# A change to a kernel

A Trainium2 kernel in raw Bass. Each change is traced through the code before it is run; then its result is given, and at the end why.

## The inputs

The reference program's inputs, by name, type and shape:

~~~text
L0_attn_x: float32 [8, 1024, 256]
L0_attn_w_qkv: float32 [768, 256]
L0_attn_w_proj: float32 [256, 256]
L0_attn_b_proj: float32 [256]
L0_ffn_gate_w: float32 [16, 256]
L0_ffn_gate_b: float32 [16]
L0_ffn_We1: float32 [16, 256, 128]
L0_ffn_be1: float32 [16, 128]
L0_ffn_We2: float32 [16, 128, 256]
L0_ffn_be2: float32 [16, 256]
L0_ffn_We3: float32 [16, 256, 128]
L0_ffn_be3: float32 [16, 128]
L0_ffn_ws1: float32 [256, 256]
L0_ffn_bs1: float32 [256]
L0_ffn_ws2: float32 [256, 256]
L0_ffn_bs2: float32 [256]
L0_ffn_ws3: float32 [256, 256]
L0_ffn_bs3: float32 [256]
~~~

## The kernel

This version passes the check below. Parts that the changes do not touch are left out, as marked.

~~~python
from contextlib import ExitStack
import numpy as np
import concourse.bass as bass
from concourse import mybir
FP32, BF16 = mybir.dt.float32, mybir.dt.bfloat16
I32, U32 = mybir.dt.int32, mybir.dt.uint32
ALU, ACT, AX = mybir.AluOpType, mybir.ActivationFunctionType, mybir.AxisListType
P = 128
BATCHES, SEQ, C = 8, 1024, 256
TOKENS = BATCHES * SEQ
NT = SEQ // P
KC = C // P
E, GROUPS, INTER = 16, 4, 128
PER_GROUP = E // GROUPS
SHARED = 2 * INTER
HALF = SEQ // 2
HEADS, HD = 16, 16
CH = P // HD
LN_EPS = 1e-5
EPS = float(np.finfo(np.float32).eps)
ROW = C + 5
REGION = TOKENS + P
TILES = 2 * TOKENS // P + E
SPARE = E * REGION
SPARE_TILES = TILES - 2 * TOKENS // P
XG_ROWS = SPARE + SPARE_TILES * P
TQ = P * 2
BE2, BS2 = 0, E * C
BPROJ = BS2 + C
NBIAS = BPROJ + C
SLOTS = 8
YSLOTS = 3
RB = 3
XS = 3
PIECES = 2
FSLOTS = 6
PIECE = NT * C // PIECES
LAYERS = 2
PAIRS = NT // 2
class Names:
    pass
def wait(eng, sem, count):
    if count > 0:
        eng.wait_ge(sem, count)
def apart(eng, passed):
    eng.sem_inc(passed, 1)
class Chain:
    def __init__(self, eng, sem):
        self.eng, self.sem, self.n = eng, sem, 0
    def did(self, ins):
        self.n += 1
        ins.then_inc(self.sem, 1)
    def settle(self):
        self.eng.wait_ge(self.sem, self.n)
    def then(self, ins):
        self.did(ins)
        self.settle()
def allocate(nc, ctx):
    m = Names()
    def sb(name, shape, dt=FP32):
        return ctx.enter_context(nc.sbuf_tensor(name, shape, dt))
    m.xres = sb("xres", [P, BATCHES, NT, C])
# ... lines 63 to 66 left out
    m.bias_rows = sb("bias_rows", [P, NBIAS], BF16)
# ... lines 68 to 71 left out
    m.ws2 = sb("ws2", [P, KC, C])
# ... lines 73 to 78 left out
    m.ones3 = sb("ones3", [P, P], BF16)
    m.ones_b = sb("ones_b", [P, P], BF16)
    m.before = sb("before", [P, P], BF16)
    m.rev = sb("rev", [P, E])
    m.earlier = sb("earlier", [P, GROUPS, GROUPS])
# ... lines 84 to 88 left out
    m.pad = sb("pad", [P, ROW])
# ... lines 90 to 103 left out
    m.tok = sb("tok", [P, BATCHES, NT])
    m.sh = sb("sh", [P, NT, E])
    m.ex = sb("ex", [P, NT, E])
    m.pr = sb("pr", [P, NT, E])
    m.sc = sb("sc", [P, NT, E])
    m.ms = sb("ms", [P, NT, E])
    m.e1 = sb("e1", [P, NT, E])
    m.ms2 = sb("ms2", [P, NT, E])
    m.pos = sb("pos", [P, NT, E])
    m.chosen = sb("chosen", [P, 2, NT, E])
    m.prod = sb("prod", [P, 2, NT, E])
    m.hi = sb("hi", [P, NT * GROUPS, 2])
    m.lo = sb("lo", [P, NT * GROUPS, 2])
    m.t1 = sb("t1", [P, NT * GROUPS, 1])
    m.mn = sb("mn", [P, NT * GROUPS, 1])
# ... lines 119 to 139 left out
    m.tabr = sb("tabr", [P, 2])
    m.first = sb("first", [P, 2])
    m.pad_to = sb("pad_to", [P, E], I32)
    m.rev_of = sb("rev_of", [P, TILES])
    m.is_expert = sb("is_expert", [P, TILES])
    m.rf = sb("rf", [P, SLOTS, 2])
    m.rw0 = sb("rw0", [P, SLOTS])
    m.rw = sb("rw", [P, SLOTS])
    m.rdest = sb("rdest", [P, SLOTS], U32)
    m.xn = sb("xn", [P, NT, C])
    m.att = sb("att", [P, NT * ROW + 2 * TQ])
    m.qT_sb = m.att[:, 0:4 * C].rearrange("p (k n) -> p k n", k=2)
    m.prod_q = m.att[:, 4 * C:6 * C]
# ... lines 153 to 158 left out
    m.bank = [ctx.enter_context(nc.psum_tensor(f"bank{i}", [P, 512], FP32)) for i in range(8)]
# ... lines 160 to 165 left out
    def part(at, n, width):
        return m.rows[:, at:at + n * width].rearrange("p (n w) -> p n w", n=n)
    m.rin = part(0, SLOTS, ROW)
    m.rT = part(SLOTS * ROW, RB, C)
    m.rgT = part(SLOTS * ROW + RB * C, RB, P)
    m.rw13 = m.att[:, 0:RB * KC * C].rearrange("p (n w) -> p n w", n=RB)
    m.rsilu = m.att[:, RB * KC * C:RB * (KC * C + P)].rearrange("p (n w) -> p n w", n=RB)
    m.ry = m.xn
    m.table = m.att[0:1, NT * ROW:NT * ROW + 2 * TQ].bitcast(I32)
    m.gT = m.work[:, :].rearrange("p (g m n) -> p g m n", g=2, m=2)
# ... lines 176 to 181 left out
PARTS = 6 * BATCHES + 1
FIRST = (0, 5, 9, 14, 18, 23, 27, 32, 37)
TAIL = range(37, 45)
HELD = range(45, PARTS)
XS_USES = tuple(len(range(k, BATCHES, XS)) for k in range(XS))
def part_of(n):
    if n == 0:
        return 0, "up", 0
    b, k = divmod(n - 1, 6)
    return ((b, "up", 1), (b, "up", 2), (b, "down", 0), (b, "up", 3), (b + 1, "up", 0), (b, "down", 1))[k]
def rows_sent(L, b):
    return 16 * 2 * NT * (L * XS_USES[b % XS] + b // XS + 1)
def program(nc, m, d, sem):
# ... lines 195 to 198 left out
    s.rows_zeroed, s.bias_placed = sem("rows_zeroed"), sem("bias_placed")
# ... lines 200 to 204 left out
    s.logits_ready, s.shift_ready, s.exp_ready = sem("logits_ready"), sem("shift_ready"), sem("exp_ready")
    s.sel_ready, s.rank_ready, s.rank_read = sem("sel_ready"), sem("rank_ready"), sem("rank_read")
    s.h1_ready, s.h3_ready, s.silu_ready = sem("h1_ready"), sem("h3_ready"), sem("silu_ready")
    s.gated_ready, s.y_ready, s.y_added = sem("gated_ready"), sem("y_ready"), sem("y_added")
    s.weights_ready, s.slots_ready, s.meta_written = sem("weights_ready"), sem("slots_ready"), sem("meta_written")
    s.pads_ready, s.padded, s.table_ready = sem("pads_ready"), sem("padded"), sem("table_ready")
    s.rows_ready, s.is_expert_ready = sem("rows_ready"), sem("is_expert_ready")
    s.tile_b13_ready, s.tile_b13_copied = sem("tile_b13_ready"), sem("tile_b13_copied")
    s.scattered = [sem(f"scattered{k}") for k in range(XS)]
    s.rT_ready, s.rT_copied, s.rw13_copied = sem("rT_ready"), sem("rT_copied"), sem("rw13_copied")
    s.rh_ready, s.rsilu_ready, s.rgated_ready = sem("rh_ready"), sem("rsilu_ready"), sem("rgated_ready")
    s.ry_ready, s.ry_scaled, s.rmeta_ready = sem("ry_ready"), sem("ry_scaled"), sem("rmeta_ready")
    s.rows_in = [sem(f"rows_in{n}") for n in range(SLOTS)]
    s.rows_out = [sem(f"rows_out{n}") for n in range(SLOTS)]
# ... lines 219 to 235 left out
    nb = NBIAS // P
    bias_f, bias_r = m.xn[:, 0, 0:nb], m.xn[:, 1, 0:nb]
    bias_p = m.xn[:, 2, :].bitcast(BF16)[:, 0:3 * nb].rearrange("p (k n) -> p k n", k=3)
    xT_ps, logits_ps, y_ps, h1_ps, h3_ps = m.bank[0], m.bank[1], m.bank[2:4], m.bank[4:6], m.bank[6:8]
    logits = logits_ps[:, 0:NT * E].rearrange("p (i e) -> p i e", e=E)
    ranks = xT_ps[:, 0:(NT + 1) * E].rearrange("p (i e) -> p i e", e=E)
    rT_ps, ry_ps, rh_ps = m.bank[0:2], m.bank[2:4], m.bank[4:4 + RB]
    axT_ps, k_ps, g_ps, q_ps, ctx_ps = m.bank[0:2], m.bank[2:4], m.bank[4], m.bank[5:7], m.bank[7]
    ay_ps = (ctx_ps, g_ps)
    gram_ps = (g_ps, ctx_ps)
    def x_tiles(b, i, n):
        return m.xres[:, b, i:i + n, :].rearrange("p i c -> p (i c)")
    def piece(n):
        b, h = divmod(n, PIECES)
        return x_tiles(b, h * NT // PIECES, NT // PIECES)
    def routed(t):
        return 0 <= t < TILES
    with nc.Block() as block:
        @block.sync
        def _(sp):
            xv = d.x.rearrange("b (p j) c -> b p (j c)", p=P)
            def load_x(b):
                sp.dma_start(m.xres[:, b, :, :].rearrange("p j c -> p (j c)"), xv[b]).then_inc(s.x_in[b], 16)
            def pads(L):
                sp.wait_ge(s.pads_ready, L + 1)
                _, starts = nc.values_load_multi_w_load_instructions(
                    m.pad_to[0:1, :], engines=(sp.engine,), min_val=0, max_val=SPARE - P,
                    skip_runtime_bounds_check_because="a region holds a row for every token and a tile more")
                for start in starts:
                    sp.dma_start(d.xg[bass.ds(start, P), :], m.pad[:]).then_inc(s.padded, 16)
            def load_rows(L):
                sp.wait_ge(s.is_expert_ready, L + 1)
                sp.wait_ge(s.padded, 16 * E * (L + 1))
                for k in range(XS):
                    sp.wait_ge(s.scattered[k], rows_sent(L, k + XS * (XS_USES[k] - 1)))
                for i in range(TILES):
                    t = L * TILES + i
                    wait(sp, s.rT_ready, t + 1 - SLOTS)
                    wait(sp, s.rmeta_ready, t + 1 - SLOTS)
                    apart(sp, s.passed)
                    row = sp.value_load(m.table[0:1, TQ + i:TQ + i + 1], min_val=0, max_val=XG_ROWS - P)
                    sp.dma_start(m.rin[:, t % SLOTS, :], d.xg[bass.ds(row, P), :]).then_inc(s.rows_in[t % SLOTS], 16)
            def all_routed(L):
                for n in range(SLOTS):
                    sp.wait_ge(s.rows_out[n], 16 * (TILES // SLOTS) * (L + 1))
            yv = d.yt.rearrange("(k b p j) c -> b p k (j c)", k=2, b=BATCHES, p=P)
            sp.dma_start(bias_f, d.biases.rearrange("(p f) -> p f", p=P)).then_inc(s.bias_loaded, 16)
            load_x(1)
            sp.wait_ge(s.bias_split, 3)
            sp.dma_start(d.bias_parts.rearrange("k (p f) -> p k f", p=P), bias_p).then_inc(s.bias_bounced, 16)
            load_x(2)
            sp.wait_ge(s.bias_bounced, 16)
            sp.wait_ge(s.rows_zeroed, 1)
            sp.dma_start(m.bias_rows[0:3, :], d.bias_parts).then_inc(s.bias_placed, 16)
            for b in range(3, BATCHES):
                load_x(b)
            for dst, src in expert_loads:
                sp.dma_start(dst, src).then_inc(s.experts_in, 16)
            sp.wait_ge(s.setup_done, 1)
            for i in range(SPARE_TILES):
                sp.dma_start(d.xg[SPARE + i * P:SPARE + (i + 1) * P, :], m.pad[:]).then_inc(s.spare_out, 16)
            pads(0)
            sp.wait_ge(s.h3_ready, 4 * 5 + 4)
            for dst, src in att_loads:
                sp.dma_start(dst, src).then_inc(s.att_weights_in, 16)
            sp.wait_ge(s.spare_out, 16 * SPARE_TILES)
            load_rows(0)
            all_routed(0)
            for n in range(BATCHES * PAIRS):
                b, h = divmod(n, PAIRS)
                wait(sp, s.combined, n - YSLOTS + 1)
                sp.dma_start(m.ylq[:, n % YSLOTS], yv[b][:, :, 2 * h * C:2 * (h + 1) * C]
                             ).then_inc(s.routed_in[n % YSLOTS], 16)
# ... lines 309 to 311 left out
            for n in range(BATCHES * PIECES):
                b, h = divmod(n, PIECES)
                wait(sp, s.f_added, 2 * (n - FSLOTS + 1))
                sp.dma_start(m.yf[n % FSLOTS], yv[b][:, :, h * PIECE:(h + 1) * PIECE]).then_inc(s.f_loaded[n % FSLOTS], 16)
        @block.tensor
        def _(pe):
            def transpose(r, n):
                g, c = divmod(n, KC)
                pe.wait_ge(s.xn_half, 2 * r + g + 1)
                wait(pe, s.xT_copied, 4 * r + n)
                if n == 0:
                    wait(pe, s.rank_read, r - 1)
                for j in range(4):
                    last = nc.tensor.transpose(xT_ps[:, j * P:(j + 1) * P],
                                               m.xs[r % BATCHES % XS][:, 4 * g + j, c * P:(c + 1) * P], m.ident[:])
                last.then_inc(s.xT_ready, 1)
            def gate(r, i):
                xnT = m.xnTs[r % BATCHES % XS]
                if i == 0:
                    pe.wait_ge(s.xT_copied, 4 * r + 4)
                    wait(pe, s.shift_ready, r)
                for c in range(KC):
                    last = nc.tensor.matmul(logits_ps[:, i * E:(i + 1) * E], xnT[:, c, i * P:(i + 1) * P],
                                            m.gate_w[:, c, :], start=c == 0, stop=c == KC - 1)
                if i == NT - 1:
                    last.then_inc(s.logits_ready, 1)
            def up(r, u, between):
# ... lines 339 to 341 left out
                wait(pe, s.gated_ready, 4 * r + u - 1)
                if r == BATCHES and u == 0:
                    pe.wait_ge(s.ay_added, PAIRS * BATCHES)
                    pe.wait_ge(s.qT_copied, PAIRS * BATCHES)
                if r % BATCHES == BATCHES - 1 and u == 3:
                    pe.wait_ge(s.rgated_ready, TILES * (r // BATCHES + 1))
                for k in range(2):
                    ws, bank, ready = ((m.ws1, h1_ps[mi], s.h1_ready), (m.ws3, h3_ps[mi], s.h3_ready))[k]
                    for c in range(KC):
                        last = nc.tensor.matmul(bank[:], ws[:, c, mi * P:(mi + 1) * P],
                                                xnT[:, c, g * HALF:(g + 1) * HALF], start=c == 0, stop=c == KC - 1)
                        if c == KC - 1:
                            last.then_inc(ready, 1)
                        between(2 * k + c)
            def down(r, g, between):
                pe.wait_ge(s.gated_ready, 4 * r + 2 * g + 2)
                if r == 0 and g == 0:
                    pe.wait_ge(s.bias_placed, 16)
                if r == BATCHES and g == 0:
                    pe.wait_ge(s.k_copied, NT * BATCHES)
                if r % BATCHES == BATCHES - 1 and g == 0:
                    pe.wait_ge(s.ry_scaled, TILES * (r // BATCHES + 1))
                for t in range(NT // 2):
                    wait(pe, s.y_added, NT * r + 4 * g + t - 1)
                    for mi in range(KC):
                        nc.tensor.matmul(y_ps[t % 2][:, 0:C], m.gT[:, g, mi, t * P:(t + 1) * P],
                                         m.ws2[:, mi, :], start=mi == 0, stop=False)
                    nc.tensor.matmul(y_ps[t % 2][:, 0:C], m.ones3[:], m.bias_rows[:, BS2:BS2 + C],
                                     start=False, stop=True).then_inc(s.y_ready, 1)
                    between(t)
            def shared(L, n, between=lambda j: None):
                b, kind, k = part_of(n)
                if b == BATCHES:
                    return
                if kind == "up":
                    up(L * BATCHES + b, k, between)
                else:
                    down(L * BATCHES + b, k, between)
            def rank(r):
                pe.wait_ge(s.sel_ready, r + 1)
                pe.wait_ge(s.xT_copied, 4 * (r + 1 if r % BATCHES == BATCHES - 1 else r + 2))
                nc.tensor.matmul(xT_ps[:, 0:(NT + 1) * E], m.before[:],
                                 m.sel[:].rearrange("p i e -> p (i e)"), start=True, stop=False)
                for i in range(NT):
                    last = nc.tensor.matmul(ranks[:, i + 1:, :], m.ones_b[:],
                                            m.sel[:, i:i + 1, :].to_broadcast([P, NT - i, E]),
                                            start=False, stop=i == NT - 1)
                last.then_inc(s.rank_ready, 1)
            def tables(L):
                pe.wait_ge(s.table_ready, L + 1)
                pe.wait_ge(s.rank_read, BATCHES * (L + 1))
                for n in range(4):
                    last = nc.tensor.matmul(xT_ps[:, n * P:(n + 1) * P], m.tabf[:, n:n + 1].to_broadcast([P, P]),
                                            m.ident[:], start=True, stop=True)
                last.then_inc(s.rows_ready, 1)
            def tile_biases(L):
                if L == 0:
                    pe.wait_ge(s.experts_in, 16 * len(expert_loads))
                pe.wait_ge(s.is_expert_ready, L + 1)
                for n in range(2):
                    last = nc.tensor.matmul(logits_ps[:, n * TILES:(n + 1) * TILES],
                                            m.b13[0:E, n * INTER:(n + 1) * INTER], m.is_expert[0:E, :],
                                            start=True, stop=True)
                last.then_inc(s.tile_b13_ready, 1)
# ... lines 406 to 409 left out
                    def gate_pair(j):
                        gate(r, 2 * j)
                        gate(r, 2 * j + 1)
                    def first_half(j):
                        if more and j % 2 == 0:
                            transpose(r + 1, j // 2)
                    def second_half(j):
                        if more and j % 2 == 0:
                            transpose(r + 1, 2 + j // 2)
# ... lines 419 to 432 left out
            def expert_at(i):
                _, (loaded,) = nc.values_load_multi_w_load_instructions(
                    m.table[0:1, i:i + 1], engines=(pe.engine,), min_val=0, max_val=(E - 1) * C,
                    skip_runtime_bounds_check_because="the table's making bounds them")
                return loaded
            def experts(L):
                pe.wait_ge(s.tile_b13_copied, L + 1)
                pe.wait_ge(s.gated_ready, 4 * (BATCHES * L + 7) + 3)
                pe.wait_ge(s.y_added, NT * (BATCHES * L + 7))
                for i in range(-2, TILES + 2):
                    t = L * TILES + i
                    if routed(i + 2):
                        a = t + 2
                        pe.wait_ge(s.rows_in[a % SLOTS], 16 * (a // SLOTS) + 16)
                        wait(pe, s.rT_copied, a - 1)
                        for c in range(KC):
                            last = nc.tensor.transpose(rT_ps[a % 2][:, c * P:(c + 1) * P],
                                                       m.rin[:, a % SLOTS, c * P:(c + 1) * P], m.ident[:])
                        last.then_inc(s.rT_ready, 1)
                    if routed(i):
                        pe.wait_ge(s.rw13_copied, t + 1)
                        pe.wait_ge(s.rT_copied, t + 1)
                        wait(pe, s.rgated_ready, t + 1 - RB)
                        for n in range(2):
                            for c in range(KC):
                                last = nc.tensor.matmul(rh_ps[t % RB][:, n * P:(n + 1) * P],
                                                        m.rw13[:, t % RB, c * C + n * INTER:c * C + (n + 1) * INTER],
                                                        m.rT[:, t % RB, c * P:(c + 1) * P],
                                                        start=c == 0, stop=c == KC - 1)
                        last.then_inc(s.rh_ready, 1)
                    if routed(i - 2):
                        y = t - 2
                        e = expert_at(i - 2)
                        pe.wait_ge(s.rgated_ready, y + 1)
                        wait(pe, s.ry_scaled, y - 1)
                        nc.tensor.matmul(ry_ps[y % 2][:, 0:C], m.rgT[:, y % RB, :],
                                         m.w2[:, bass.ds(e, C)], start=True, stop=False)
                        nc.tensor.matmul(ry_ps[y % 2][:, 0:C], m.ones3[:],
                                         m.bias_rows[:, BE2:BE2 + E * C][:, bass.ds(e, C)],
                                         start=False, stop=True).then_inc(s.ry_ready, 1)
            def a_transpose(b, n):
                g, c = divmod(n, KC)
                pe.wait_ge(s.a_xn_half, 2 * b + g + 1)
                wait(pe, s.a_xT_copied, 4 * b + n - 1)
                if b == 0 and n == 0:
                    pe.wait_ge(s.rT_copied, TILES)
                for j in range(4):
                    last = nc.tensor.transpose(axT_ps[n % 2][:, j * P:(j + 1) * P],
                                               m.xn[:, 4 * g + j, c * P:(c + 1) * P], m.ident[:])
                last.then_inc(s.a_xT_ready, 1)
            def keys(b, i):
                pe.wait_ge(s.a_xT_copied, 4 * b + (2 if i < PAIRS else 4))
                wait(pe, s.k_copied, NT * b + i - 1)
                if b == 0 and i == 0:
                    pe.wait_ge(s.y_added, NT * BATCHES)
                for c in range(KC):
                    last = nc.tensor.matmul(k_ps[i % 2][:, 0:C], m.xnT[:, c, i * P:(i + 1) * P],
                                            m.w_qkv[:, c, C:2 * C], start=c == 0, stop=c == KC - 1)
                last.then_inc(s.k_ready, 1)
            def gram(b, i):
                pe.wait_ge(s.k_copied, NT * b + i + 1)
                if i == 0:
                    wait(pe, s.ay_added, PAIRS * b)
                if b == 0 and i == 0:
                    pe.wait_ge(s.gated_ready, 4 * BATCHES)
                for c in range(KC):
                    last = nc.tensor.matmul(gram_ps[c][:, 0:C], m.xn[:, i, c * P:(c + 1) * P], m.kq[:, i, :],
                                            start=i == 0, stop=i == NT - 1)
                if i == NT - 1:
                    last.then_inc(s.g_ready, 1)
            def queries(b, p):
                if p < 2:
                    wait(pe, s.qT_copied, PAIRS * (b - 1) + p + 3)
                else:
                    pe.wait_ge(s.q_copied, PAIRS * b + p - 1)
                for t in range(2):
                    i = 2 * p + t
                    for c in range(KC):
                        last = nc.tensor.matmul(q_ps[p % 2][:, t * C:(t + 1) * C], m.xnT[:, c, i * P:(i + 1) * P],
                                                m.w_qkv[:, c, 0:C], start=c == 0, stop=c == KC - 1)
                last.then_inc(s.q_ready, 1)
            def spread_ksum(b):
                pe.wait_ge(s.ksum_ready, 2 * b + 2)
                pe.wait_ge(s.g_copied, 2 * b + 2)
                for h in range(2):
                    last = nc.tensor.matmul(ctx_ps[:, 0:C], m.ones_f[:], m.ksum_part[:, h, :],
                                            start=h == 0, stop=h == 1)
                last.then_inc(s.ksum_spread, 1)
            def context(b):
                pe.wait_ge(s.ksum_copied, b + 1)
                for c in range(KC):
                    for q in range(KC):
                        last = nc.tensor.matmul(ctx_ps[:, C + c * P:C + (c + 1) * P],
                                                m.w_qkv[:, q, 2 * C + c * P:2 * C + (c + 1) * P],
                                                m.g_sb[:, q, c * P:(c + 1) * P], start=q == 0, stop=q == KC - 1)
                last.then_inc(s.ctx_ready, 1)
            def mixer(b):
                pe.wait_ge(s.ctx_masked, b + 1)
                for c in range(KC):
                    last = nc.tensor.matmul(g_ps[:, c * C:(c + 1) * C], m.ctx_sb[:, c, :], m.w_proj[:, c, :],
                                            start=True, stop=True)
                last.then_inc(s.mixer_ready, 1)
            def transpose_q(b, p):
                pe.wait_ge(s.q_scaled, PAIRS * b + p + 1)
                if p < 2:
                    pe.wait_ge(s.q_copied, PAIRS * b + p + 3)
                else:
                    pe.wait_ge(s.qT_copied, PAIRS * b + p - 1)
                for t in range(2):
                    for c in range(KC):
                        n = t * KC + c
                        last = nc.tensor.transpose(q_ps[p % 2][:, n * P:(n + 1) * P],
                                                   m.kq[:, 2 * p + t, c * P:(c + 1) * P], m.ident[:])
                last.then_inc(s.qT_ready, 1)
# ... lines 547 to 602 left out
        def _(act):
# ... lines 604 to 629 left out
            def shared(L, n):
                b, kind, u = part_of(n)
                if b == BATCHES or kind == "down":
                    return
                mi = u % 2
                act.wait_ge(s.h1_ready, 4 * (L * BATCHES + b) + u + 1)
                nc.scalar.activation(m.silu[:, mi, :], h1_ps[mi][:], ACT.Silu,
                                     bias=m.bs1[:, mi:mi + 1]).then_inc(s.silu_ready, 1)
            def exponentials(r):
                act.wait_ge(s.shift_ready, r + 1)
                nc.scalar.activation(m.ex[:], m.sh[:], ACT.Exp).then_inc(s.exp_ready, 1)
            def meta(r):
                b = r % BATCHES
                xs = m.xs[b % XS]
                act.wait_ge(s.weights_ready, r + 1)
                nc.scalar.copy(xs[:, :, C:C + 1], m.tok[:, b, :].rearrange("p (i o) -> p i o", o=1))
                nc.scalar.copy(xs[:, :, C + 1:C + 3], m.rr[:].rearrange("p k i -> p i k"))
                nc.scalar.copy(xs[:, :, C + 3:C + 5], m.weight[:].rearrange("p k i -> p i k")).then_inc(s.meta_written, 1)
# ... lines 648 to 672 left out
            def expert_at(i):
                _, (loaded,) = nc.values_load_multi_w_load_instructions(
                    m.table[0:1, i:i + 1], engines=(act.engine,), min_val=0, max_val=(E - 1) * C,
                    skip_runtime_bounds_check_because="the table's making bounds them")
                return loaded
            def experts(L):
                act.wait_ge(s.tile_b13_copied, L + 1)
                if L == 0:
                    act.wait_ge(s.experts_in, 16 * len(expert_loads))
                for i in range(-2, TILES):
                    t = L * TILES + i
                    if routed(i + 2):
                        a = t + 2
                        act.wait_ge(s.rT_ready, a + 1)
                        wait(act, s.rh_ready, a + 1 - RB)
                        nc.scalar.copy(m.rT[:, a % RB, :], rT_ps[a % 2][:, 0:C]).then_inc(s.rT_copied, 1)
                        nc.scalar.copy(m.rw13[:, a % RB, :].rearrange("p (c n) -> p c n", c=KC),
                                       w13[:, :, bass.ds(expert_at(i + 2), C)]).then_inc(s.rw13_copied, 1)
                    if routed(i):
                        act.wait_ge(s.rh_ready, t + 1)
                        wait(act, s.rgated_ready, t + 1 - RB)
                        nc.scalar.activation(m.rsilu[:, t % RB, :], rh_ps[t % RB][:, 0:P], ACT.Silu,
                                             bias=m.tile_b13[:, 0, i:i + 1]).then_inc(s.rsilu_ready, 1)
            def a_normalise(b, tiles):
                act.wait_ge(s.a_nmr_ready, b + 1)
                wait(act, s.g_ready, b)
                for i in tiles:
                    last = nc.scalar.activation(m.xn[:, i, :], m.xres[:, b, i, :], ACT.Identity,
                                                bias=m.nmr[:, i:i + 1], scale=m.rstd[:, i:i + 1])
                    if i % PAIRS == PAIRS - 1:
                        last.then_inc(s.a_xn_half, 1)
            def a_copy_xT(b, n):
                g, c = divmod(n, KC)
                act.wait_ge(s.a_xT_ready, 4 * b + n + 1)
                wait(act, s.q_ready, PAIRS * b)
                if b == 0:
                    act.wait_ge(s.h3_ready, 4 * BATCHES)
                nc.scalar.copy(m.xnT[:, c, g * HALF:(g + 1) * HALF], axT_ps[n % 2][:]).then_inc(s.a_xT_copied, 1)
            def relu_k(b, i):
                act.wait_ge(s.k_ready, NT * b + i + 1)
                wait(act, s.qT_ready, PAIRS * (b - 1) + i // 2 + 1)
                if b == 0:
                    act.wait_ge(s.y_ready, NT * BATCHES)
                nc.scalar.activation(m.kq[:, i, :], k_ps[i % 2][:, 0:C], ACT.Relu).then_inc(s.k_copied, 1)
            def relu_q(b, p):
                act.wait_ge(s.q_ready, PAIRS * b + p + 1)
                act.wait_ge(s.g_ready, b + 1)
                act.wait_ge(s.ksum_ready, 2 * b + 2)
                nc.scalar.activation(m.kq[:, 2 * p:2 * p + 2, :].rearrange("p t n -> p (t n)"), q_ps[p % 2][:],
                                     ACT.Relu).then_inc(s.q_copied, 1)
            def copy_qT(b, p):
                act.wait_ge(s.qT_ready, PAIRS * b + p + 1)
                wait(act, s.ay_ready, PAIRS * b + p - 1)
                nc.scalar.copy(m.qT_sb[:, p % 2, :], q_ps[p % 2][:]).then_inc(s.qT_copied, 1)
# ... lines 727 to 781 left out
        def _(dve):
            TT, TR = nc.vector.tensor_tensor, nc.vector.tensor_reduce
            ch = Chain(dve, s.dve_steps)
            def per_tile(ap):
                return ap.rearrange("p (i o) -> p i o", o=1).to_broadcast([P, NT, E])
            def per_expert(ap):
                return ap[:].rearrange("p (o e) -> p o e", o=1).to_broadcast([P, NT, E])
            def stats(b, tiles):
                for i in tiles:
                    last = nc.vector.bn_stats(m.stat[:, i, :], m.xres[:, b, i, :])
                ch.did(last)
            def aggregate(ready):
                ch.settle()
                for i in range(NT):
                    last = nc.vector.bn_aggr(m.mv[:, i, :], m.stat[:, i, :])
                ch.then(last)
                nc.vector.tensor_scalar(m.ve[:], m.mv[:, :, 1], LN_EPS, None, ALU.add).then_inc(ready, 1)
            def route_stats(r):
                b = r % BATCHES
                if r < BATCHES:
                    dve.wait_ge(s.x_in[b], 16)
                stats(b, range(NT))
                aggregate(s.stats_ready)
            def negate_mean(r):
                dve.wait_ge(s.rstd_ready, r + 1)
                wait(dve, s.xn_half, 2 * r)
                nc.vector.scalar_tensor_tensor(m.nmr[:], m.mv[:, :, 0], -1.0, m.rstd[:], ALU.mult,
                                               ALU.mult).then_inc(s.nmr_ready, 1)
                dve.wait_ge(s.nmr_ready, r + 1)
            def choose(scores_ap, best, k):
                ch.then(TR(best[:], scores_ap, AX.X, ALU.max))
                ch.then(TT(m.e1[:], scores_ap, per_tile(best[:]), ALU.is_equal))
                yield
                ch.then(TT(m.e1[:], m.e1[:], per_expert(m.rev), ALU.mult))
                ch.then(TR(m.rr[:, k], m.e1[:], AX.X, ALU.max))
                yield
                ch.then(TT(m.chosen[:, k], per_expert(m.rev), per_tile(m.rr[:, k]), ALU.is_equal))
# ... lines 819 to 836 left out
            def route_work(r):
# ... lines 838 to 849 left out
                ch.then(TR(m.mx[:], logits, AX.X, ALU.max))
                TT(m.sh[:], logits, per_tile(m.mx[:]), ALU.subtract).then_inc(s.shift_ready, 1)
                yield
                dve.wait_ge(s.exp_ready, r + 1)
# ... lines 854 to 936 left out
            def table_rows(L):
                dve.wait_ge(s.rows_ready, L + 1)
                nc.vector.tensor_copy(m.table, xT_ps[0:1, :])
                ch.then(nc.vector.tensor_scalar(m.rev_of[:], xT_ps[:, 0:TILES], -1.0 / C, float(E), ALU.mult, ALU.add))
                nc.vector.tensor_tensor(m.is_expert[:], m.rev_of[:], m.rev_part[:, 0:1].to_broadcast([P, TILES]),
                                        ALU.is_equal).then_inc(s.is_expert_ready, 1)
            def tile_biases(L):
                dve.wait_ge(s.tile_b13_ready, L + 1)
                nc.vector.tensor_copy(m.tile_b13[:].rearrange("p n t -> p (n t)"),
                                      logits_ps[:, 0:2 * TILES]).then_inc(s.tile_b13_copied, 1)
            def gated(r, u):
                g, mi = divmod(u, 2)
                dve.wait_ge(s.h3_ready, 4 * r + u + 1)
                dve.wait_ge(s.silu_ready, 4 * r + u + 1)
                wait(dve, s.y_ready, NT * (r - 1) + 4 * g + 4)
                if r == BATCHES:
                    dve.wait_ge(s.qT_ready, BATCHES * PAIRS)
                nc.vector.scalar_tensor_tensor(m.gT[:, g, mi, :], h3_ps[mi][:], m.bs3[:, mi:mi + 1], m.silu[:, mi, :],
                                               ALU.add, ALU.mult).then_inc(s.gated_ready, 1)
            def add_shared(r, i):
                dve.wait_ge(s.y_ready, NT * r + i + 1)
                x = m.xres[:, r % BATCHES, i, :]
                nc.vector.scalar_tensor_tensor(x, y_ps[i % 2][:, 0:C], 0.5, x, ALU.mult, ALU.add).then_inc(s.y_added, 1)
            def shared(L, n, work, steps):
                b, kind, k = part_of(n)
                r = L * BATCHES + b
                if b == BATCHES or kind == "up":
                    for _ in range(steps):
                        next(work, None)
                    if b < BATCHES:
                        gated(r, k)
                    return
                for t in range(4):
                    add_shared(r, 4 * k + t)
                    for _ in range(steps * t // 4, steps * (t + 1) // 4):
                        next(work, None)
# ... lines 973 to 991 left out
            def flags(i, t):
                n = t % SLOTS
                r, flag = m.rin[:, n, :], m.rf[:, n, :]
                dve.wait_ge(s.rows_in[n], 16 * (t // SLOTS) + 16)
                wait(dve, s.rows_out[n], 16 * (t // SLOTS))
                ch.did(TT(flag, r[:, C + 1:C + 3], m.rev_of[:, i:i + 1].to_broadcast([P, 2]), ALU.is_equal))
            def places(t):
                n = t % SLOTS
                r, flag = m.rin[:, n, :], m.rf[:, n, :]
                ch.settle()
                nc.vector.tensor_scalar(m.rdest[:, n:n + 1], flag[:, 1:2], float(TOKENS), r[:, C:C + 1], ALU.mult, ALU.add)
                ch.did(nc.vector.tensor_scalar(m.rw0[:, n:n + 1], flag[:, 0:1], r[:, C + 3:C + 4], None, ALU.mult))
            def row_weight(t):
                n = t % SLOTS
                r, flag = m.rin[:, n, :], m.rf[:, n, :]
                ch.settle()
                nc.vector.scalar_tensor_tensor(m.rw[:, n:n + 1], flag[:, 1:2], r[:, C + 4:C + 5], m.rw0[:, n:n + 1],
                                               ALU.mult, ALU.add).then_inc(s.rmeta_ready, 1)
            def experts(L):
                for i in range(-1, TILES + 2):
                    t = L * TILES + i
                    if routed(i + 1):
                        flags(i + 1, t + 1)
                    if routed(i):
                        dve.wait_ge(s.rsilu_ready, t + 1)
                        wait(dve, s.ry_ready, t + 1 - RB)
                        nc.vector.scalar_tensor_tensor(
                            m.rgT[:, t % RB, :], rh_ps[t % RB][:, P:2 * P], m.tile_b13[:, 1, i:i + 1],
                            m.rsilu[:, t % RB, :], ALU.add, ALU.mult).then_inc(s.rgated_ready, 1)
                    if routed(i + 1):
                        places(t + 1)
                    if routed(i - 2):
                        y = t - 2
                        n = y % SLOTS
                        dve.wait_ge(s.ry_ready, y + 1)
                        dve.wait_ge(s.rmeta_ready, y + 1)
                        wait(dve, s.rows_out[n], 16 * (y // SLOTS))
                        nc.vector.tensor_scalar(m.ry[:, n, :], ry_ps[y % 2][:, 0:C], m.rw[:, n:n + 1], None,
                                                ALU.mult).then_inc(s.ry_scaled, 1)
                    if routed(i + 1):
                        row_weight(t + 1)
            def combine(b, h):
                n = PAIRS * b + h
                y = m.ylq[:, n % YSLOTS]
                x = x_tiles(b, 2 * h, 2)
                dve.wait_ge(s.routed_in[n % YSLOTS], 16 * (n // YSLOTS + 1))
                ch.then(TT(x, x, y[:, 0, :], ALU.add))
                TT(x, x, y[:, 1, :], ALU.add).then_inc(s.combined, 1)
                dve.wait_ge(s.combined, n + 1)
                stats(b, range(2 * h, 2 * h + 2))
            def a_negate_mean(b):
                dve.wait_ge(s.a_rstd_ready, b + 1)
                wait(dve, s.a_xn_half, 2 * b)
                nc.vector.scalar_tensor_tensor(m.nmr[:], m.mv[:, :, 0], -1.0, m.rstd[:], ALU.mult,
                                               ALU.mult).then_inc(s.a_nmr_ready, 1)
                dve.wait_ge(s.a_nmr_ready, b + 1)
            def sum_keys(b, h):
                dve.wait_ge(s.k_copied, NT * b + 4 * h + 4)
                wait(dve, s.ksum_spread, b)
                TR(m.ksum_part[:, h, :], m.kq[:, 4 * h:4 * h + 4, :].rearrange("p i n -> p n i"), AX.X,
                   ALU.add).then_inc(s.ksum_ready, 1)
            def mask(b):
                dve.wait_ge(s.ctx_ready, b + 1)
                wait(dve, s.mixer_ready, b)
                for c in range(KC):
                    last = TT(m.ctx_sb[:, c, :], ctx_ps[:, C + c * P:C + (c + 1) * P], m.head_mask[:], ALU.mult)
                last.then_inc(s.ctx_masked, 1)
            def scale(b, p):
# ... lines 1060 to 1068 left out
                TT(q, q, m.z[:].rearrange("p (h o) -> p h o", o=1).to_broadcast([P, 2 * HEADS, HD]),
                   ALU.mult).then_inc(s.q_scaled, 1)
                dve.wait_ge(s.q_scaled, PAIRS * b + p + 1)
            def add(b, p):
                dve.wait_ge(s.ay_ready, PAIRS * b + p + 1)
                x = x_tiles(b, 2 * p, 2)
                TT(x, x, ay_ps[p % 2][:], ALU.add).then_inc(s.ay_added, 1)
            nc.vector.memset(m.bias_rows[:, :].bitcast(U32), 0).then_inc(s.rows_zeroed, 1)
            dve.wait_ge(s.bias_loaded, 16)
            nc.vector.tensor_copy(bias_p[:, 0], bias_f).then_inc(s.bias_split, 1)
# ... lines 1079 to 1127 left out
            ch.then(nc.vector.tensor_copy(m.carry[:], m.region0[:]))
            negate_mean(BATCHES + 1)
            route(1)
            experts(1)
            for n in HELD:
                shared(1, n, iter(()), 0)
            for n in range(BATCHES * PIECES):
                x, y = piece(n), m.yf[n % FSLOTS]
                dve.wait_ge(s.f_loaded[n % FSLOTS], 16 * (n // FSLOTS + 1))
                TT(x, x, y[:, 0, :], ALU.add).then_inc(s.f_added, 1)
                dve.wait_ge(s.f_added, 2 * n + 1)
                TT(x, x, y[:, 1, :], ALU.add).then_inc(s.f_added, 1)
        @block.gpsimd
        def _(pool):
            ch = Chain(pool, s.pool_steps)
            small = dict(allow_small_or_imprecise_dtypes=True)
            def rstd(r):
                pool.wait_ge(s.stats_ready, r + 1)
                wait(pool, s.xn_half, 2 * r)
                apart(pool, s.passed)
                nc.gpsimd.tensor_tensor(m.rstd[:], m.ve[:], m.minus_half[:], ALU.pow).then_inc(s.rstd_ready, 1)
            def a_rstd(b):
                pool.wait_ge(s.a_stats_ready, b + 1)
                wait(pool, s.a_xn_half, 2 * b)
                apart(pool, s.passed)
                nc.gpsimd.tensor_tensor(m.rstd[:], m.ve[:], m.minus_half[:], ALU.pow).then_inc(s.a_rstd_ready, 1)
            def scatter(r, k):
                b = r % BATCHES
                xs = m.xs[b % XS]
                for i in range(NT):
                    nc.gpsimd.indirect_dma_start(
                        out=d.xg, out_offset=bass.IndirectOffsetOnAxis(ap=m.slots[:, b % XS, k, i:i + 1], axis=0),
                        in_=xs[:, i, :], in_offset=None).then_inc(s.scattered[b % XS], 16)
            def route(L):
                for b in range(BATCHES):
                    r = L * BATCHES + b
                    pool.wait_ge(s.meta_written, r + 1)
                    pool.wait_ge(s.slots_ready, r + 1)
                    apart(pool, s.passed)
                    scatter(r, 0)
                    if b + 3 < BATCHES:
                        rstd(r + 3)
                    scatter(r, 1)
            def experts(L):
                for i in range(TILES):
                    t = L * TILES + i
                    n = t % SLOTS
                    pool.wait_ge(s.ry_scaled, t + 1)
                    pool.wait_ge(s.rmeta_ready, t + 1)
                    apart(pool, s.passed)
                    nc.gpsimd.indirect_dma_start(
                        out=d.yt, out_offset=bass.IndirectOffsetOnAxis(ap=m.rdest[:, n:n + 1], axis=0),
                        in_=m.ry[:, n, :], in_offset=None,
                        bounds_check=2 * TOKENS - 1, oob_is_err=False).then_inc(s.rows_out[n], 16)
            ch.did(nc.gpsimd.memset(m.minus_half[:], -0.5))
            ch.did(nc.gpsimd.memset(m.ident[:], 0.0))
            ch.did(nc.gpsimd.memset(m.ones3[:], 0.0))
            ch.did(nc.gpsimd.memset(m.before[:], 0.0))
            ch.did(nc.gpsimd.memset(m.earlier[:], 0.0))
            ch.did(nc.gpsimd.memset(m.head_mask[:], 1.0))
# ... lines 1188 to 1200 left out
                                           base=0, pattern=[[-1, P]], channel_multiplier=1))
            ch.did(nc.gpsimd.affine_select(out=m.earlier[:], in_=m.earlier[:], compare_op=ALU.is_ge, fill=1.0,
                                           base=0, pattern=[[-1, GROUPS], [1, GROUPS]], channel_multiplier=0))
            hm = m.head_mask[:].rearrange("p (h d) -> p h d", d=HD)
            ch.did(nc.gpsimd.affine_select(out=hm, in_=hm, compare_op=ALU.is_ge, fill=0.0, base=0,
                                           pattern=[[-HD, CH], [0, HD]], channel_multiplier=1))
            ch.did(nc.gpsimd.memset(m.pad[:, C:C + 1], float(2 * TOKENS)))
            ch.did(nc.gpsimd.memset(m.pad[:, C + 1:C + 3], -1.0))
            ch.settle()
            ch.then(nc.gpsimd.affine_select(out=hm, in_=hm, compare_op=ALU.is_ge, fill=0.0, base=HD - 1,
                                            pattern=[[HD, CH], [0, HD]], channel_multiplier=-1))
            pool.sem_inc(s.setup_done, 1)
            rstd(0)
            rstd(1)
            rstd(2)
            route(0)
            experts(0)
            for b in range(BATCHES):
                a_rstd(b)
# ... lines 1220 to 1224 left out
            for n in range(SLOTS):
                pool.wait_ge(s.rows_out[n], 16 * (TILES // SLOTS) * LAYERS)
def build(nc, drams):
    d = Names()
# ... lines 1229 to 1235 left out
    d.ws2 = drams["ws2"]
    d.bs1 = drams["bs1"]
    d.bs3 = drams["bs3"]
    d.w_qkv = drams["w_qkv"]
    d.w_proj = drams["w_proj"]
    d.be13 = drams["be13"]
    d.biases = drams["biases"]
    d.out = drams["out"]
    d.xg = nc.dram_tensor("expert_rows", (XG_ROWS, ROW), FP32, kind="Internal").ap()
    d.yt = nc.dram_tensor("routed_rows", (2 * TOKENS, C), FP32, kind="Internal").ap()
    d.bias_parts = nc.dram_tensor("bias_parts", (3, NBIAS), BF16, kind="Internal").ap()
    with ExitStack() as ctx:
        m = allocate(nc, ctx)
        def sem(name):
            return ctx.enter_context(nc.semaphore(name))
        program(nc, m, d, sem)
def kernel(**inputs):
# ... lines 1253 to 1256 left out
    def chunks(w):
        return w.reshape(-1, P, w.shape[1]).transpose(1, 0, 2)
# ... lines 1259 to 1278 left out
    for name, v in laid.items():
        v = np.ascontiguousarray(v)
        arrays[f"in_{name}"] = v
        drams[name] = nc.dram_tensor(f"in_{name}", v.shape, mybir.dt.from_np(v.dtype), kind="ExternalInput").ap()
    drams["out"] = nc.dram_tensor("out_0", (BATCHES, SEQ, C), FP32, kind="ExternalOutput").ap()
# ... lines 1284 to 1287 left out
~~~

## The check

Each version is built for the chip and then run in the instruction-level simulator with its race detector on. The run must end, and the outputs must be finite and agree with the reference within bounds. A version can fail by a data race, a semaphore race, a deadlock, NaN or inf, wrong values, a read of memory that it has not written, or a refusal by the build. The simulator fills memory that was never written with NaN and refuses most reads of bytes that still belong to an earlier tile. The race detector takes semaphore waits and drains, with what follows from them, as order. Queue order serves between TensorE's matmuls and transposes, except in the row-tile case below; on another engine it does not order a compute instruction's write after an earlier compute instruction's read, whatever the distance. It also counts as data races, when nothing orders them, two engines on one PSUM bank and 32-partition quadrant, reads included; two matmuls from different row tiles of one tiling mode into one bank and quadrant; and two Pool instructions in which different Q7 cores both read or both write the same 16 partitions, the cores being counted from each operand's start partition. A wait on an engine's compute instruction covers its earlier compute instructions. Most reads of SBUF or PSUM bytes last written under another tensor's name are refused, padding included.

## Change 1, to the kernel above

~~~diff
--- before.py
+++ after.py
@@ -107,9 +107,9 @@
     m.pr = sb("pr", [P, NT, E])
     m.sc = sb("sc", [P, NT, E])
     m.ms = sb("ms", [P, NT, E])
-    m.e1 = sb("e1", [P, NT, E])
+    m.e1 = m.sh
     m.ms2 = sb("ms2", [P, NT, E])
-    m.pos = sb("pos", [P, NT, E])
+    m.pos = m.ex
     m.chosen = sb("chosen", [P, 2, NT, E])
     m.prod = sb("prod", [P, 2, NT, E])
     m.hi = sb("hi", [P, NT * GROUPS, 2])
@@ -143,6 +143,7 @@
     m.rev_of = sb("rev_of", [P, TILES])
     m.is_expert = sb("is_expert", [P, TILES])
     m.rf = sb("rf", [P, SLOTS, 2])
+    m.half_bs2 = sb("half_bs2", [P, C])
     m.rw0 = sb("rw0", [P, SLOTS])
     m.rw = sb("rw", [P, SLOTS])
     m.rdest = sb("rdest", [P, SLOTS], U32)
@@ -208,6 +209,7 @@
     s.gated_ready, s.y_ready, s.y_added = sem("gated_ready"), sem("y_ready"), sem("y_added")
     s.weights_ready, s.slots_ready, s.meta_written = sem("weights_ready"), sem("slots_ready"), sem("meta_written")
     s.pads_ready, s.padded, s.table_ready = sem("pads_ready"), sem("padded"), sem("table_ready")
+    s.bs2_in, s.bias_added = sem("bs2_in"), sem("bias_added")
     s.rows_ready, s.is_expert_ready = sem("rows_ready"), sem("is_expert_ready")
     s.tile_b13_ready, s.tile_b13_copied = sem("tile_b13_ready"), sem("tile_b13_copied")
     s.scattered = [sem(f"scattered{k}") for k in range(XS)]
@@ -239,7 +241,7 @@
     xT_ps, logits_ps, y_ps, h1_ps, h3_ps = m.bank[0], m.bank[1], m.bank[2:4], m.bank[4:6], m.bank[6:8]
     logits = logits_ps[:, 0:NT * E].rearrange("p (i e) -> p i e", e=E)
     ranks = xT_ps[:, 0:(NT + 1) * E].rearrange("p (i e) -> p i e", e=E)
-    rT_ps, ry_ps, rh_ps = m.bank[0:2], m.bank[2:4], m.bank[4:4 + RB]
+    rT_ps, ry_ps, rh_ps = m.bank[0:2], (m.bank[2], m.bank[3], m.bank[7]), m.bank[4:4 + RB]
     axT_ps, k_ps, g_ps, q_ps, ctx_ps = m.bank[0:2], m.bank[2:4], m.bank[4], m.bank[5:7], m.bank[7]
     ay_ps = (ctx_ps, g_ps)
     gram_ps = (g_ps, ctx_ps)
@@ -278,7 +280,9 @@
             def all_routed(L):
                 for n in range(SLOTS):
                     sp.wait_ge(s.rows_out[n], 16 * (TILES // SLOTS) * (L + 1))
-            yv = d.yt.rearrange("(k b p j) c -> b p k (j c)", k=2, b=BATCHES, p=P)
+            yv = d.yt[0:2 * TOKENS, :].rearrange("(k b p j) c -> b p k (j c)", k=2, b=BATCHES, p=P)
+            sp.dma_start(m.half_bs2[:], d.biases[BS2:BS2 + C].rearrange("(o c) -> o c", o=1).to_broadcast([P, C])
+                         ).then_inc(s.bs2_in, 16)
             sp.dma_start(bias_f, d.biases.rearrange("(p f) -> p f", p=P)).then_inc(s.bias_loaded, 16)
             load_x(1)
             sp.wait_ge(s.bias_split, 3)
@@ -345,6 +349,7 @@
                     pe.wait_ge(s.qT_copied, PAIRS * BATCHES)
                 if r % BATCHES == BATCHES - 1 and u == 3:
                     pe.wait_ge(s.rgated_ready, TILES * (r // BATCHES + 1))
+                    pe.wait_ge(s.ry_scaled, TILES * (r // BATCHES + 1))
                 for k in range(2):
                     ws, bank, ready = ((m.ws1, h1_ps[mi], s.h1_ready), (m.ws3, h3_ps[mi], s.h3_ready))[k]
                     for c in range(KC):
@@ -355,8 +360,6 @@
                         between(2 * k + c)
             def down(r, g, between):
                 pe.wait_ge(s.gated_ready, 4 * r + 2 * g + 2)
-                if r == 0 and g == 0:
-                    pe.wait_ge(s.bias_placed, 16)
                 if r == BATCHES and g == 0:
                     pe.wait_ge(s.k_copied, NT * BATCHES)
                 if r % BATCHES == BATCHES - 1 and g == 0:
@@ -364,10 +367,9 @@
                 for t in range(NT // 2):
                     wait(pe, s.y_added, NT * r + 4 * g + t - 1)
                     for mi in range(KC):
-                        nc.tensor.matmul(y_ps[t % 2][:, 0:C], m.gT[:, g, mi, t * P:(t + 1) * P],
-                                         m.ws2[:, mi, :], start=mi == 0, stop=False)
-                    nc.tensor.matmul(y_ps[t % 2][:, 0:C], m.ones3[:], m.bias_rows[:, BS2:BS2 + C],
-                                     start=False, stop=True).then_inc(s.y_ready, 1)
+                        last = nc.tensor.matmul(y_ps[t % 2][:, 0:C], m.gT[:, g, mi, t * P:(t + 1) * P],
+                                                m.ws2[:, mi, :], start=mi == 0, stop=mi == KC - 1)
+                    last.then_inc(s.y_ready, 1)
                     between(t)
             def shared(L, n, between=lambda j: None):
                 b, kind, k = part_of(n)
@@ -437,6 +439,8 @@
                 return loaded
             def experts(L):
                 pe.wait_ge(s.tile_b13_copied, L + 1)
+                if L == 0:
+                    pe.wait_ge(s.bias_placed, 16)
                 pe.wait_ge(s.gated_ready, 4 * (BATCHES * L + 7) + 3)
                 pe.wait_ge(s.y_added, NT * (BATCHES * L + 7))
                 for i in range(-2, TILES + 2):
@@ -464,10 +468,10 @@
                         y = t - 2
                         e = expert_at(i - 2)
                         pe.wait_ge(s.rgated_ready, y + 1)
-                        wait(pe, s.ry_scaled, y - 1)
-                        nc.tensor.matmul(ry_ps[y % 2][:, 0:C], m.rgT[:, y % RB, :],
+                        wait(pe, s.ry_scaled, y + 1 - RB)
+                        nc.tensor.matmul(ry_ps[y % RB][:, 0:C], m.rgT[:, y % RB, :],
                                          m.w2[:, bass.ds(e, C)], start=True, stop=False)
-                        nc.tensor.matmul(ry_ps[y % 2][:, 0:C], m.ones3[:],
+                        nc.tensor.matmul(ry_ps[y % RB][:, 0:C], m.ones3[:],
                                          m.bias_rows[:, BE2:BE2 + E * C][:, bass.ds(e, C)],
                                          start=False, stop=True).then_inc(s.ry_ready, 1)
             def a_transpose(b, n):
@@ -954,6 +958,8 @@
                 nc.vector.scalar_tensor_tensor(m.gT[:, g, mi, :], h3_ps[mi][:], m.bs3[:, mi:mi + 1], m.silu[:, mi, :],
                                                ALU.add, ALU.mult).then_inc(s.gated_ready, 1)
             def add_shared(r, i):
+                if r % BATCHES == BATCHES - 1 and i == 0:
+                    dve.wait_ge(s.bias_added, 2 * (r // BATCHES) + 1)
                 dve.wait_ge(s.y_ready, NT * r + i + 1)
                 x = m.xres[:, r % BATCHES, i, :]
                 nc.vector.scalar_tensor_tensor(x, y_ps[i % 2][:, 0:C], 0.5, x, ALU.mult, ALU.add).then_inc(s.y_added, 1)
@@ -1026,12 +1032,14 @@
                         dve.wait_ge(s.ry_ready, y + 1)
                         dve.wait_ge(s.rmeta_ready, y + 1)
                         wait(dve, s.rows_out[n], 16 * (y // SLOTS))
-                        nc.vector.tensor_scalar(m.ry[:, n, :], ry_ps[y % 2][:, 0:C], m.rw[:, n:n + 1], None,
+                        nc.vector.tensor_scalar(m.ry[:, n, :], ry_ps[y % RB][:, 0:C], m.rw[:, n:n + 1], None,
                                                 ALU.mult).then_inc(s.ry_scaled, 1)
                     if routed(i + 1):
                         row_weight(t + 1)
             def combine(b, h):
                 n = PAIRS * b + h
+                if n == 0:
+                    dve.wait_ge(s.bias_added, 2)
                 y = m.ylq[:, n % YSLOTS]
                 x = x_tiles(b, 2 * h, 2)
                 dve.wait_ge(s.routed_in[n % YSLOTS], 16 * (n // YSLOTS + 1))
@@ -1131,6 +1139,7 @@
             experts(1)
             for n in HELD:
                 shared(1, n, iter(()), 0)
+            dve.wait_ge(s.bias_added, 2 * LAYERS)
             for n in range(BATCHES * PIECES):
                 x, y = piece(n), m.yf[n % FSLOTS]
                 dve.wait_ge(s.f_loaded[n % FSLOTS], 16 * (n // FSLOTS + 1))
@@ -1168,6 +1177,17 @@
                     if b + 3 < BATCHES:
                         rstd(r + 3)
                     scatter(r, 1)
+            def add_bias(L, i):
+                if i >= 2 * NT * BATCHES:
+                    return
+                if i == 0:
+                    pool.wait_ge(s.y_added, NT * (BATCHES * L + 7))
+                b, j = (BATCHES - 1 + i // (2 * NT)) % BATCHES, i % (2 * NT)
+                c = j % 2 * P
+                x = m.xres[:, b, j // 2, c:c + P]
+                last = nc.gpsimd.tensor_tensor(x, x, m.half_bs2[:, c:c + P], ALU.add)
+                if i in (2 * NT - 1, 2 * NT * BATCHES - 1):
+                    last.then_inc(s.bias_added, 1)
             def experts(L):
                 for i in range(TILES):
                     t = L * TILES + i
@@ -1177,8 +1197,8 @@
                     apart(pool, s.passed)
                     nc.gpsimd.indirect_dma_start(
                         out=d.yt, out_offset=bass.IndirectOffsetOnAxis(ap=m.rdest[:, n:n + 1], axis=0),
-                        in_=m.ry[:, n, :], in_offset=None,
-                        bounds_check=2 * TOKENS - 1, oob_is_err=False).then_inc(s.rows_out[n], 16)
+                        in_=m.ry[:, n, :], in_offset=None).then_inc(s.rows_out[n], 16)
+                    add_bias(L, i)
             ch.did(nc.gpsimd.memset(m.minus_half[:], -0.5))
             ch.did(nc.gpsimd.memset(m.ident[:], 0.0))
             ch.did(nc.gpsimd.memset(m.ones3[:], 0.0))
@@ -1204,12 +1224,14 @@
             hm = m.head_mask[:].rearrange("p (h d) -> p h d", d=HD)
             ch.did(nc.gpsimd.affine_select(out=hm, in_=hm, compare_op=ALU.is_ge, fill=0.0, base=0,
                                            pattern=[[-HD, CH], [0, HD]], channel_multiplier=1))
-            ch.did(nc.gpsimd.memset(m.pad[:, C:C + 1], float(2 * TOKENS)))
+            ch.did(nc.gpsimd.iota(m.pad[:, C:C + 1], [[1, 1]], base=2 * TOKENS, channel_multiplier=1, **small))
             ch.did(nc.gpsimd.memset(m.pad[:, C + 1:C + 3], -1.0))
             ch.settle()
             ch.then(nc.gpsimd.affine_select(out=hm, in_=hm, compare_op=ALU.is_ge, fill=0.0, base=HD - 1,
                                             pattern=[[HD, CH], [0, HD]], channel_multiplier=-1))
             pool.sem_inc(s.setup_done, 1)
+            pool.wait_ge(s.bs2_in, 16)
+            ch.then(nc.gpsimd.tensor_scalar(m.half_bs2[:], m.half_bs2[:], 0.5, None, ALU.mult))
             rstd(0)
             rstd(1)
             rstd(2)
@@ -1242,7 +1264,7 @@
     d.biases = drams["biases"]
     d.out = drams["out"]
     d.xg = nc.dram_tensor("expert_rows", (XG_ROWS, ROW), FP32, kind="Internal").ap()
-    d.yt = nc.dram_tensor("routed_rows", (2 * TOKENS, C), FP32, kind="Internal").ap()
+    d.yt = nc.dram_tensor("routed_rows", (2 * TOKENS + P, C), FP32, kind="Internal").ap()
     d.bias_parts = nc.dram_tensor("bias_parts", (3, NBIAS), BF16, kind="Internal").ap()
     with ExitStack() as ctx:
         m = allocate(nc, ctx)
~~~

### Trace

1. Hunks in order.
 - `m.e1 = m.sh`, `m.pos = m.ex`: two [P, NT, E] buffers (512 B per partition each) go and the names become aliases.
 - `half_bs2` [P, C] FP32 added: 1024 B per partition, equal to what was freed.
 - Semaphores `bs2_in`, `bias_added`.
 - `ry_ps` gets a third bank, `m.bank[7]`.
 - `yv` covers rows 0..2*TOKENS of a longer `yt`; a broadcast load of `half_bs2`.
 - `up`, u == 3: adds a wait on `ry_scaled`. `down`: loses the `bias_placed` wait and the bias matmul. `experts` on PE: gains the `bias_placed` wait; `y % 2` becomes `y % RB`.
 - DVE: waits on `bias_added` in `add_shared`, in `combine` and before the final pieces.
 - Pool: `add_bias`; the scatter loses `bounds_check`; `pad[:, C]` becomes an iota; `half_bs2` is halved in place; `yt` grows by P rows.

2. Aliases. Could ScalarE still read `sh` when `e1` is written? DVE writes `sh`, increments `shift_ready`, then runs `dve.wait_ge(s.exp_ready, r + 1)`; that wait covers the `Exp` read. `choose` comes later, and its printed `e1` steps are `ch.then`, hence settled before the next `sh` write. `pos` on `ex`: the next `Exp` waits for `shift_ready`, a later DVE increment, which covers earlier DVE reads of `pos`. The order of the last `ex` read and first `pos` write lies in left-out lines of `route_work`, and the verdict does not rest on it. Both names denote one tensor object, so no read under a foreign name arises.

3. `half_bs2` first bytes. The SP load writes all 128 partitions and increments `bs2_in` by 16; Pool runs `pool.wait_ge(s.bs2_in, 16)`, then a `ch.then` multiply by 0.5. SBUF operands are legal on GpSimd. `add_bias` follows on Pool after that settled wait.

4. Bank 7. Its other users are `h3_ps[1]`, `ctx_ps`, `gram_ps[1]`, `ay_ps[0]`. In layer 0, PE `experts` waits for `gated_ready` 4*7+3 = 31, so u = 0, 1, 2 of batch 7 are read; bank 7 was last read at u = 1. The next `h3_ps[1]` write is u = 3, part n = 46 in `HELD`, and it now waits for `ry_scaled` 144. In layer 1 the counts are 63 and 288. The attention `gram` waits for `gated_ready` 32, which follows that u = 3. `rh_ps` uses banks 4 to 6. Closed by `pe.wait_ge(s.ry_scaled, TILES * (r // BATCHES + 1))`.

5. Rotation of `ry_ps`. y = 0, 1, 2 use banks 2, 3, 7 without a wait on scaling; y = 3 reuses bank 2 and waits for `ry_scaled` 1; y = 143 uses bank 7 and waits for 141, covering y = 140. DVE reads with the same `y % RB`. Layer 1 begins at y = 144, remainder 0. Matches.

6. `bias_placed`. `down` no longer reads `bias_rows`; the first reader on PE is now the `ones3` matmul in `experts`, after the new wait. Does the removed wait leave `bias_p` in `xn` exposed to `ry` writes? The first `ry` write waits for `ry_ready`, whose matmul follows `bias_placed`, and SP issued that load after `bias_bounced`. Ordered.

7. The down group: mi = 0 starts and mi = 1 stops, then `last.then_inc(s.y_ready, 1)`. The count stays one per tile.

8. `add_bias`. i = 0..127 works; i = 128..143 returns. i = 0..15 touches batch 7, then 16 steps each for 0..6. At i = 0 `y_added` is 56 (layer 1: 120), so batches 0..6 are finished by DVE. Batch 7's `add_shared` waits for `bias_added` 1 (layer 1: 3), incremented at i = 15; `combine` waits for 2, incremented at i = 127; the final pieces wait for 4. Could ScalarE still be normalising batch 7? Pool passed `meta_written` 8 in `route`, and that ScalarE instruction comes after the normalise feeding batch 7's logits. Deadlock is not seen: batch 6's `down` (n = 42) lies in `TAIL`, before DVE's `experts`. The value is also right: 0.5*(y + bs2) is split into two additions.

9. Scatter indices. `pad[:, C]` was 16384 on every row and `bounds_check=2 * TOKENS - 1` dropped those writes. Now pad row p holds 16384 + p, with `rr` columns -1. `rev_of` is E minus an expert number, so the flags are 0 and `rdest` = 16384 + p, at most 16511. `yt` has 16512 rows, so it is in bounds. Within one tile the pad rows are consecutive, so indices are unique.

10. Are indices unique across tiles in flight? There are 144 tiles for 16384 rows. Each expert's last partial tile carries a tail of pad rows starting at 16384, and each spare tile carries all 128, writing rows 16384..16511 whole. Two such tiles always occur: 128 full tiles would need every expert count divisible by 128, and then 16 spare tiles remain. Otherwise partial tails and spares together hold 144*128 - 16384 = 2048 pad rows.

11. What orders two scatters? Tile t waits for `ry_scaled` t+1 and `rmeta_ready` t+1. DVE waits `rows_out[n]` only for 16 * (y // SLOTS), that is, tile t-8. Take consecutive spare tiles 142 and 143: slots 6 and 7, waiting on tiles 134 and 135. Nothing waits for 142's completion before 143 is issued; `add_bias` returns at once for i >= 128. The Trainium skill's DMA page says DMAs through the same engine or queue are not ordered in their writes, and only the completion semaphore orders them. `rows_out` differs per slot, so both write the same DRAM rows with no order.

12. Would values suffer? No: `yv` never reads rows 16384 and up. The overlap is harmless to the output but is a write-write overlap in DRAM. Within a layer, earlier scatters touched distinct rows, the pad writes having been dropped.

13. Weighing. Banks, aliases, bias waits and counts close. The dump rows of `yt` are written by several unordered scatters, on every schedule where spare tiles are adjacent. The remaining doubt is whether the detector resolves indirect destinations row by row. The forecast is a data race on `routed_rows`.

Verdict before the run: it fails with a data race (chance of passing: 33 in 100).

### Result

The version failed with a data race.

~~~text
RaceCondition: Single-core race (core 0)
WRITE(routed_rows) without proper synchronization with prior op WRITE(routed_rows) that updates rows_out2 to 16, but this WRITE only waited on rows_out2 >= 0. Both are SDMA packets (numbered per (queue, engine) ring, over the whole run, in the order their producers registered them): prior is packet #130 on SWDGE queue 0 (qPoolDynamic) engine 7; current is packet #133 on SWDGE queue 0 (qPoolDynamic) engine 6: different SDMA engines of one queue, and nothing but a waited semaphore orders packets across engines. Remedy: wait the earlier DMA's semaphore before issuing the later one, or keep every  [cut]
Prior Instruction I-29129 :  PL DMACopy out=[dt.float32@routed_rows_set:[[256, 16512], [1, 256]]] in=[dt.float32@xn_set+512:[[2048, 128], [1, 256]], dt.uint32@rdest_set+2:[[8, 128], [1, 1]], R[Pool_last_index_29127]] queue=qPoolDynamic mode=Copy oob_is_err=True cce_op=AluOpType.bypass single_packet=False ant_dge_precooked=False  update:S[rows_out2]+=16
Current Instruction I-29150 :  PL DMACopy out=[dt.float32@routed_rows_set:[[256, 16512], [1, 256]]] in=[dt.float32@xn_set+1280:[[2048, 128], [1, 256]], dt.uint32@rdest_set+5:[[8, 128], [1, 1]], R[Pool_last_index_29148]] queue=qPoolDynamic mode=Copy oob_is_err=True cce_op=AluOpType.bypass single_packet=False ant_dge_precooked=False  update:S[rows_out5]+=16
~~~

## Trying a fix

Steps 10 to 12 found it. The prior scatter takes `rows_out2` to 16, so it is tile 2; the current one, on `rows_out5`, is tile 5, with `rows_out2` waited only to 0. Both reach dump rows of `routed_rows`, on engines 7 and 6. The message's remedy is cut. Consecutive scatters need a completion wait.

~~~diff
--- before.py
+++ after.py
@@ -1195,4 +1195,5 @@
                     pool.wait_ge(s.ry_scaled, t + 1)
                     pool.wait_ge(s.rmeta_ready, t + 1)
+                    wait(pool, s.rows_out[(t - 1) % SLOTS], 16 * ((t - 1) // SLOTS + 1))
                     apart(pool, s.passed)
                     nc.gpsimd.indirect_dma_start(
~~~

Each scatter now waits for the full count of the one before, so all writes to the dump rows form one chain, across both layers too. At t = 0 the count is 0 and `wait` skips it; t = 8 asks `rows_out[7]` for 16. The awaited DMA is already issued, so no deadlock arises. Scatters no longer overlap, which is the price. The unprinted use of `pos` and a fault later in the run, hidden so far, remain the risk. Chance of passing: 86 in 100.

The patched version passed the check.

The run confirms that chaining every scatter to the one before removes the race on `routed_rows`; the patched version was not run on a chip. It cures the fault but over-orders: scatters without any pad row wait too, and all overlap between scatters is given up. Restoring `bounds_check=2 * TOKENS - 1, oob_is_err=False` at the scatter would keep the overlap but take back that part of the change. The aliases and other hunks were not tested alone.

## Why change 1 failed

Indices that are unique within one DMA say nothing about two DMAs in flight. The Trainium skill's DMA page says that nothing orders DMAs across engines, and that the ordering an author has is the completion semaphore.

In the original kernel every pad row held 16384, and `bounds_check=2 * TOKENS - 1` dropped it, so within a layer each write that landed had a row of its own.

By the code only the checker objects: `yv` takes `d.yt[0:2 * TOKENS, :]`, so no one reads the contested rows.

The trace in hindsight. The forecast was right, and by the right cause. Steps 9, 10 and 12 hold and decided it, with the missing wait that step 11 names.

Step 11 is false in "DVE waits `rows_out[n]` only for 16 * (y // SLOTS), that is, tile t-8". `flags` waits on `rows_out` too and runs three tiles ahead of the scaling, so `ry_scaled` for tile 5 already follows tile 0's completion, t-5. Tile 2 stays uncovered.

Its example, tiles 142 and 143, is a later pair than the one reported. The result settles step 13's doubt: the detector does resolve the shared destination rows. Step 2 left the `ex`/`pos` order to lines left out; the patched version passed with both aliases in place.

To carry over. When dropped out-of-range scatter writes are turned into writes to real spare rows, check uniqueness of destinations across all scatters in flight, not just within one DMA, and count which completion waits precede each issue.
